# A change to a kernel

A Trainium2 kernel in Tile. Each change is traced through the code before it is run; then its result is given, and at the end why.

## The reference

~~~python
import numpy as np
import jax
import jax.numpy as jnp
def _softmax(x, axis=-1):
    return jax.nn.softmax(x, axis=axis)
def _gelu(x):
    return jax.nn.gelu(x, approximate=True)
def _silu(x):
    return jax.nn.silu(x)
def _sigmoid(x):
    return jax.nn.sigmoid(x)
def _layernorm(x, axis=-1, eps=1e-05):
    m = jnp.mean(x, axis=axis, keepdims=True)
    v = jnp.var(x, axis=axis, keepdims=True)
    return (x - m) / jnp.sqrt(v + eps)
def _scatter_add(tgt, idx, src, axis=0):
    return tgt.at[idx].add(src)
def _segment_sum(src, seg, n):
    return jax.ops.segment_sum(src, seg, n)
kernel_name = 'mk_adaln_ffn_d1_seqx_r4_c4f3bc'
def setup_inputs(seed: int=0):
    np.random.seed(seed)
    _w = jnp.asarray
    def _rec_inputs():
        import jax
        import jax.numpy as jnp
        _rk = jax.random.key(seed)
        x = -1.394e-06 + 0.9999 * jax.random.normal(jax.random.fold_in(_rk, 1), (8, 256, 512), jnp.float32)
        _lenS = 256 - jax.random.randint(jax.random.fold_in(_rk, 7), (8,), 0, max(1, 256 // 4) + 1, jnp.int32)
        _lenS2 = 256 - jax.random.randint(jax.random.fold_in(_rk, 8), (8,), 0, max(1, 256 // 4) + 1, jnp.int32)
        cond_2048 = -0.00499425 + 1.0058 * jax.random.normal(jax.random.fold_in(_rk, 11), (8, 512), jnp.float32)
        return (x, cond_2048)
    x, cond_2048 = _rec_inputs()
    def _L0_cond_setup():
        import jax, jax.numpy as jnp
        import numpy as np
        B, T, D = (16, 128, 512)
        key = jax.random.key(seed)
        k0, k1, k2, k3 = jax.random.split(key, 4)
        scale = 1.0 / np.sqrt(D)
        return {'initial_state': jax.random.normal(k0, (B, D), jnp.float32), 'inputs': jax.random.normal(k1, (B, T, D), jnp.float32), 'W_ih': jax.random.normal(k2, (D, 3 * D), jnp.float32) * scale, 'W_hh': jax.random.normal(k3, (D, 3 * D), jnp.float32) * scale, 'b_ih': jnp.zeros((3 * D,), jnp.float32), 'b_hh': jnp.zeros((3 * D,), jnp.float32)}
    _L0_cond_all = _L0_cond_setup()
    _L0_cond_in = {k: v for k, v in _L0_cond_all.items() if k in ('W_ih', 'W_hh', 'b_ih', 'b_hh')}
    del _L0_cond_all
    def _L0_ffn_setup():
        import jax, jax.numpy as jnp
        import numpy as np
        H = 512
        E = 8
        TOPK = 2
        I_MOE = 256
        I_SH = 1024
        def _silu_and_mul(gu):
            g, u = jnp.split(gu, 2, axis=-1)
            return jax.nn.silu(g) * u
        key = jax.random.key(seed)
        ks = jax.random.split(key, 6)
        s = lambda *sh: 1.0 / np.sqrt(sh[-2])
        hidden_states = jax.random.normal(ks[0], (2, 256, H), dtype=jnp.float32)
        w_gate = jax.random.normal(ks[1], (H, E), dtype=jnp.float32) * (1.0 / np.sqrt(H))
        w_gate_up = jax.random.normal(ks[2], (E, H, 2 * I_MOE), dtype=jnp.float32) * (1.0 / np.sqrt(H))
        w_down = jax.random.normal(ks[3], (E, I_MOE, H), dtype=jnp.float32) * (1.0 / np.sqrt(I_MOE))
        w_sh_gate_up = jax.random.normal(ks[4], (H, 2 * I_SH), dtype=jnp.float32) * (1.0 / np.sqrt(H))
        w_sh_down = jax.random.normal(ks[5], (I_SH, H), dtype=jnp.float32) * (1.0 / np.sqrt(I_SH))
        return {'hidden_states': hidden_states, 'w_gate': w_gate, 'w_gate_up': w_gate_up, 'w_down': w_down, 'w_sh_gate_up': w_sh_gate_up, 'w_sh_down': w_sh_down}
    _L0_ffn_all = _L0_ffn_setup()
    _L0_ffn_in = {k: v for k, v in _L0_ffn_all.items() if k in ('w_gate', 'w_gate_up', 'w_down', 'w_sh_gate_up', 'w_sh_down')}
    del _L0_ffn_all
    return {'x': x, 'cond_2048': cond_2048, 'L0_cond_W_ih': _L0_cond_in['W_ih'], 'L0_cond_W_hh': _L0_cond_in['W_hh'], 'L0_cond_b_ih': _L0_cond_in['b_ih'], 'L0_cond_b_hh': _L0_cond_in['b_hh'], 'L0_ffn_w_gate': _L0_ffn_in['w_gate'], 'L0_ffn_w_gate_up': _L0_ffn_in['w_gate_up'], 'L0_ffn_w_down': _L0_ffn_in['w_down'], 'L0_ffn_w_sh_gate_up': _L0_ffn_in['w_sh_gate_up'], 'L0_ffn_w_sh_down': _L0_ffn_in['w_sh_down']}
def reference(x, cond_2048, L0_cond_W_ih, L0_cond_W_hh, L0_cond_b_ih, L0_cond_b_hh, L0_ffn_w_gate, L0_ffn_w_gate_up, L0_ffn_w_down, L0_ffn_w_sh_gate_up, L0_ffn_w_sh_down):
    import jax
    import jax.numpy as jnp
    def _L0_cond_ref(initial_state, inputs, W_ih, W_hh, b_ih, b_hh):
        import jax, jax.numpy as jnp
        import numpy as np
        B, T, D = (16, 128, 512)
        def cell(h, x):
            gi = x @ W_ih + b_ih
            gh = h @ W_hh + b_hh
            i_r, i_z, i_n = jnp.split(gi, 3, axis=-1)
            h_r, h_z, h_n = jnp.split(gh, 3, axis=-1)
            r = jax.nn.sigmoid(i_r + h_r)
            z = jax.nn.sigmoid(i_z + h_z)
            n = jnp.tanh(i_n + r * h_n)
            h_new = (1.0 - z) * n + z * h
            return (h_new, h_new)
        xs = jnp.swapaxes(inputs, 0, 1)
        _, hs = jax.lax.scan(cell, initial_state, xs)
        return jnp.swapaxes(hs, 0, 1)
    def _L0_ffn_ref(hidden_states, w_gate, w_gate_up, w_down, w_sh_gate_up, w_sh_down):
        import jax, jax.numpy as jnp
        import numpy as np
        H = 512
        E = 8
        TOPK = 2
        I_MOE = 256
        I_SH = 1024
        def _silu_and_mul(gu):
            g, u = jnp.split(gu, 2, axis=-1)
            return jax.nn.silu(g) * u
        orig_shape = hidden_states.shape
        x = hidden_states.reshape(-1, orig_shape[-1])
        router_logits = x @ w_gate
        probs = jax.nn.softmax(router_logits, axis=-1)
        topk_w, topk_ids = jax.lax.top_k(probs, TOPK)
        topk_w = topk_w / jnp.sum(topk_w, axis=-1, keepdims=True)
        combine = jnp.sum(topk_w[..., None] * jax.nn.one_hot(topk_ids, E, dtype=x.dtype), axis=1)
        gu = jnp.einsum('th,ehf->etf', x, w_gate_up)
        act = _silu_and_mul(gu)
        eo = jnp.einsum('eti,eih->eth', act, w_down)
        routed = jnp.einsum('te,eth->th', combine, eo)
        shared = _silu_and_mul(x @ w_sh_gate_up) @ w_sh_down
        return (routed + shared).reshape(orig_shape)
    x = x + _L0_ffn_ref(_L0_cond_ref(cond_2048, x, L0_cond_W_ih, L0_cond_W_hh, L0_cond_b_ih, L0_cond_b_hh), L0_ffn_w_gate, L0_ffn_w_gate_up, L0_ffn_w_down, L0_ffn_w_sh_gate_up, L0_ffn_w_sh_down)
    return x
_drawn_inputs = setup_inputs
def setup_inputs(seed=0):
    import zlib
    import numpy as np
    out = dict(_drawn_inputs(seed))
    spreads = {'L0_cond_b_ih': (0.0, 0.1), 'L0_cond_b_hh': (0.0, 0.339)}
    factors = {}
    for name, (base, spread) in spreads.items():
        noise = np.random.default_rng([zlib.crc32(name.encode()), seed]).standard_normal(out[name].shape)
        drawn = base * np.exp(spread * noise) if base else spread * noise
        out[name] = jnp.asarray(drawn.astype(out[name].dtype))
    for name, factor in factors.items():
        out[name] = (out[name] * factor).astype(out[name].dtype)
    return out
~~~

## The kernel

This version passes the check below. Lines that stand in the diff are not repeated here, as marked.

~~~python
# ... lines 1 to 10 stand in the diff
PSUM = bass.MemoryType.PSUM
P = 128
# ... lines 13 to 18 stand in the diff
    tc: tile.TileContext,
    x: bass.AP,
    h0: bass.AP,
    w_ih: bass.AP,
    w_hh: bass.AP,
    b_ih: bass.AP,
    b_hh: bass.AP,
    w_gate: bass.AP,
    w_gate_up: bass.AP,
    w_down: bass.AP,
    w_sh_gate_up: bass.AP,
    w_sh_down: bass.AP,
    out: bass.AP,
):
    nc = tc.nc
    B, T, D = x.shape
    G3 = w_ih.shape[1]
    E = w_gate.shape[1]
    IM = w_down.shape[1]
    ISH = w_sh_down.shape[0]
# ... lines 39 to 84 stand in the diff
    h0v = h0.rearrange("b (q j i) -> b j q i", q=NQ, j=4)
    for j in range(4):
# ... lines 87 to 121 stand in the diff
        for q in range(NQ):
            nc.tensor.transpose(ps[:, q, :], x_tiles[k][:, q * P : (q + 1) * P], ident)
        xT = two.tile([P, NQ, P], F32, tag="xT", name=f"xT_{k}", bufs=1)
# ... lines 125 to 147 stand in the diff
    def open_gates(n):
        c, t = divmod(n, SC)
# ... lines 150 to 166 stand in the diff
                nc.tensor.matmul(
                    ps[32 * j : 32 * (j + 1), 0 : 3 * P].rearrange("p (a i) -> p a i", i=32),
                    hT[:, q, :],
                    whh_v[:, q, :, j, :],
                    start=False,
                    stop=(q == NQ - 1),
                    skip_group_check=True,
                )
        hf = h.rearrange("p q i -> p (q i)")
        rz = state.tile([P, 2 * P], F32, tag="rz", name=f"rz_{n}")
        nc.scalar.activation(rz, ps[:, 0 : 2 * P], AF.Sigmoid)
        nt = state.tile([P, P], F32, tag="nt", name=f"nt_{n}")
        nc.vector.tensor_tensor(nt, ps[:, 2 * P : 3 * P], rz[:, 0:P], ALU.mult)
        nc.vector.tensor_tensor(nt, seeds[c % NS][:, ts, 3 * P : 4 * P], nt, ALU.add)
        nn = state.tile([P, P], F32, tag="nn", name=f"nn_{n}")
        nc.scalar.activation(nn, nt, AF.Tanh)
        if n + 1 < T:
            open_gates(n + 1)
        omz = state.tile([P, P], F32, tag="omz", name=f"omz_{n}")
        nc.vector.tensor_scalar(omz, rz[:, P : 2 * P], -1.0, 1.0, ALU.mult, ALU.add)
        zh = state.tile([P, P], F32, tag="zh", name=f"zh_{n}")
        nc.vector.tensor_tensor(zh, rz[:, P : 2 * P], hf, ALU.mult)
        nc.vector.tensor_tensor(nn, omz, nn, ALU.mult)
        nc.vector.tensor_tensor(hf, nn, zh, ALU.add)
        transpose_state(n + 1)
        if t == 0:
            hc_of[k] = two.tile([P, NQ, P], F32, tag="hc", name=f"hc_{k}")
        nc.gpsimd.tensor_copy(
# ... lines 195 to 202 stand in the diff
            nc.tensor.matmul(ps, hc[:, q, :], wg[:, q, :], start=(q == 0), stop=(q == NQ - 1))
        lg = two.tile([P, E], F32, tag="lg", name=f"lg_{k}")
        nc.scalar.copy(lg, ps)
        of_j = lg.unsqueeze(1).broadcast_to([P, E, E])
        of_e = lg.unsqueeze(2).broadcast_to([P, E, E])
        gt = two.tile([P, E, E], F32, tag="gt", name=f"gt_{k}", bufs=1)
        eq = two.tile([P, E, E], F32, tag="eq", name=f"eq_{k}", bufs=1)
        nc.vector.tensor_tensor(gt, of_j, of_e, ALU.is_gt)
        nc.vector.tensor_tensor(eq, of_j, of_e, ALU.is_equal)
        nc.vector.tensor_tensor(eq, eq, before, ALU.mult)
# ... lines 213 to 323 stand in the diff
]
_OUTS = [((8, 256, 512), "float32")]
def kernel(**inputs):
    import numpy as _np
    import concourse.bacc as _bacc
    import concourse.tile as _tile
    from concourse import mybir as _mybir
    from concourse.bass_utils import run_bass_kernel_spmd as _run
    nc = _bacc.Bacc("TRN2", target_bir_lowering=False, num_devices=1)
    arrays, args = {}, []
    for name in _INS:
        a = _np.ascontiguousarray(inputs[name])
        arrays[f"in_{name}_dram"] = a
        args.append(nc.dram_tensor(f"in_{name}_dram", a.shape, _mybir.dt.from_np(a.dtype), kind="ExternalInput").ap())
    for i, (shape, dtype) in enumerate(_OUTS):
        dt = _mybir.dt.from_np(_np.dtype(dtype))
        args.append(nc.dram_tensor(f"out_{i}_dram", shape, dt, kind="ExternalOutput").ap())
    with _tile.TileContext(nc) as tc:
        kernel_body(tc, *args)
    r = _run(nc, [arrays], core_ids=[0])
    return r.results[0]["out_0_dram"]
~~~

## The check

Each version is built for the chip and then run in the instruction-level simulator with its race detector on. The run must end, and the outputs must be finite and agree with the reference within bounds. A version can fail by a data race, a semaphore race, a deadlock, NaN or inf, wrong values, a read of memory that it has not written, or a refusal by the build. The simulator fills memory that was never written with NaN and refuses most reads of bytes that still belong to an earlier tile. Tile gives a tile its slot at its first write; tiles of one tag take their slots in the order in which the code first writes them, while other ready work may be reordered; a deadlock over slots is found when the kernel is built.

## Change 1, to the kernel above

~~~diff
--- before.py
+++ after.py
@@ -1,10 +1,12 @@
+from collections import deque
 from contextlib import ExitStack
 import concourse.bass as bass
 import concourse.tile as tile
 from concourse import mybir
-from concourse.masks import make_identity
+from concourse.masks import make_identity, make_upper_triangular
 from concourse._compat import with_exitstack
 F32 = mybir.dt.float32
+I32 = mybir.dt.int32
 AF = mybir.ActivationFunctionType
 ALU = mybir.AluOpType
 AX = mybir.AxisListType
@@ -13,6 +15,7 @@
 TS = 16
 SC = 4
 NS = 2
+WINDOWS = (5, 5, 5)
 @with_exitstack
 def kernel_body(
     ctx: ExitStack,
@@ -39,46 +42,49 @@
     NQ = D // P
     NB = T // TS
     NSH = ISH // IM
-    NU = E + NSH
     NF = IM // P
     assert B * TS == P and D == 512 and G3 == 3 * D and IM == 256 and ISH % IM == 0
+    ends = [sum(WINDOWS[: w + 1]) for w in range(len(WINDOWS))]
+    assert ends[-1] < NB
+    WT = max(WINDOWS) * P
+    NT = (2 * WT - E) // P + E
+    NM = WT // P
+    n_tiles = [(2 * w * P - E) // P + E for w in WINDOWS]
+    def window_of(k):
+        return next((w for w, e in enumerate(ends) if k < e), None)
     const = ctx.enter_context(tc.tile_pool(name="const", bufs=1))
     wts = ctx.enter_context(tc.tile_pool(name="wts", bufs=1))
-    stream = ctx.enter_context(tc.tile_pool(name="stream", bufs=2))
-    xpool = ctx.enter_context(tc.tile_pool(name="xpool", bufs=4))
+    up_pool = ctx.enter_context(tc.tile_pool(name="up", bufs=2))
+    down_pool = ctx.enter_context(tc.tile_pool(name="down", bufs=3))
+    xpool = ctx.enter_context(tc.tile_pool(name="xpool", bufs=5))
+    one = ctx.enter_context(tc.tile_pool(name="one", bufs=1))
     state = ctx.enter_context(tc.tile_pool(name="state", bufs=1))
     two = ctx.enter_context(tc.tile_pool(name="two", bufs=2))
     three = ctx.enter_context(tc.tile_pool(name="three", bufs=3))
+    kept = ctx.enter_context(tc.tile_pool(name="kept", bufs=2 * max(WINDOWS) + 2))
     dram = ctx.enter_context(tc.tile_pool(name="dram", bufs=1, space=bass.MemoryType.DRAM))
+    dram2 = ctx.enter_context(tc.tile_pool(name="dram2", bufs=2, space=bass.MemoryType.DRAM))
     ps_gru = ctx.enter_context(tc.tile_pool(name="ps_gru", bufs=1, space=PSUM))
     ps_mm = ctx.enter_context(tc.tile_pool(name="ps_mm", bufs=3, space=PSUM))
     ps_t = ctx.enter_context(tc.tile_pool(name="ps_t", bufs=2, space=PSUM))
     ps_o = ctx.enter_context(tc.tile_pool(name="ps_o", bufs=1, space=PSUM))
+    ctx.enter_context(tc.manual_schedule())
     x_tiles = {}
     def load_x(k):
         xt = xpool.tile([P, D], F32, tag="x", name=f"x_{k}")
         for b in range(B):
             nc.sync.dma_start(xt[b * TS : (b + 1) * TS, :], x[b, k * TS : (k + 1) * TS, :])
         x_tiles[k] = xt
-    def load_w_ih(g, k):
-        t = stream.tile([P, NQ, D], F32, tag="stream", name=f"wih_{k}_{g}")
-        nc.sync.dma_start(t, w_ih[:, g * D : (g + 1) * D].rearrange("(q p) n -> p q n", p=P))
-        return t
-    def load_w_sh(c, k):
-        t = stream.tile([P, NQ, 2, IM], F32, tag="stream", name=f"wsh_{k}_{c}")
-        src = w_sh_gate_up.rearrange("(q p) (two c f) -> p q two c f", p=P, two=2, f=IM)
-        for two_i in range(2):
-            nc.sync.dma_start(t[:, :, two_i, :], src[:, :, two_i, c, :])
-        return t.rearrange("p q two f -> p q (two f)")
     load_x(0)
+    wih = wts.tile([P, NQ, G3], F32, name="wih")
+    for g in range(3):
+        nc.sync.dma_start(
+            wih[:, :, g * D : (g + 1) * D],
+            w_ih[:, g * D : (g + 1) * D].rearrange("(q p) n -> p q n", p=P),
+        )
     bias = const.tile([P, G3], F32, name="bias")
     nc.gpsimd.dma_start(bias, b_ih.partition_broadcast(P))
-    gi = const.tile([P, 4, 4, P], F32, name="gi")
-    gi_dram = [dram.tile([P, 4, 4 * P], F32, name=f"gid_{i}") for i in range(2)]
-    seeds = [const.tile([P, SC, 4 * P], F32, name=f"seeds_{i}") for i in range(NS)]
-    for sd in seeds:
-        nc.gpsimd.memset(sd, 0.0)
-    bias_h = stream.tile([P, G3], F32, tag="stream", name="bias_h")
+    bias_h = up_pool.tile([P, G3], F32, tag="wu", name="bias_h")
     nc.gpsimd.dma_start(bias_h, b_hh.partition_broadcast(P))
     h = state.tile([P, NQ, 32], F32, name="h")
     nc.vector.memset(h, 0.0)
@@ -87,35 +93,61 @@
         nc.gpsimd.dma_start(h[32 * j : 32 * j + B], h0v[:, j])
     whh = wts.tile([P, NQ, G3], F32, name="whh")
     for q in range(NQ):
-        nc.scalar.dma_start(whh[:, q, :], w_hh[q * P : (q + 1) * P, :])
+        nc.sync.dma_start(whh[:, q, :], w_hh[q * P : (q + 1) * P, :])
+    load_x(1)
     wg = wts.tile([P, NQ, E], F32, name="wg")
-    nc.scalar.dma_start(wg, w_gate.rearrange("(q p) e -> p q e", p=P))
-    w_up, w_dn = [], []
-    wshd = w_sh_down.rearrange("(c f p) n -> c p f n", p=P, f=NF)
-    for u in range(NU):
-        t = wts.tile([P, NF, D], F32, name=f"wdn_{u}")
-        if u < E:
-            wu = wts.tile([P, NQ, 2 * IM], F32, name=f"wup_{u}")
-            nc.scalar.dma_start(wu, w_gate_up[u].rearrange("(q p) n -> p q n", p=P))
-            w_up.append(wu)
-            nc.scalar.dma_start(t, w_down[u].rearrange("(f p) n -> p f n", p=P))
-        else:
-            nc.scalar.dma_start(t, wshd[u - E])
-        w_dn.append(t)
+    wsu = [wts.tile([P, NQ, 2, IM], F32, name=f"wsu_{c}") for c in range(NSH)]
+    wsd = [wts.tile([P, NF, D], F32, name=f"wsd_{c}") for c in range(NSH)]
+    def load_shared():
+        nc.sync.dma_start(wg, w_gate.rearrange("(q p) e -> p q e", p=P))
+        up = w_sh_gate_up.rearrange("(q p) (two c f) -> p q two c f", p=P, two=2, f=IM)
+        down = w_sh_down.rearrange("(c f p) n -> c p f n", p=P, f=NF)
+        for c in range(NSH):
+            for two_i in range(2):
+                nc.sync.dma_start(wsu[c][:, :, two_i, :], up[:, :, two_i, c, :])
+            nc.sync.dma_start(wsd[c], down[c])
     ident = const.tile([P, P], F32, name="ident")
     make_identity(nc, ident)
+    tri = const.tile([P, P], F32, name="tri")
+    make_upper_triangular(nc, tri, val=1.0, diag=False)
+    ones = const.tile([P, P], F32, name="ones")
+    nc.gpsimd.memset(ones, 1.0)
     before = const.tile([P, E, E], F32, name="before")
-    nc.vector.memset(before, 0.0)
-    for e in range(1, E):
-        nc.vector.memset(before[:, e, 0:e], 1.0)
-    nc.vector.tensor_tensor(bias[:, 0 : 2 * D], bias[:, 0 : 2 * D], bias_h[:, 0 : 2 * D], ALU.add)
+    upto = const.tile([P, E, E], F32, name="upto")
+    nc.gpsimd.memset(before, 0.0)
+    nc.gpsimd.memset(upto, 0.0)
+    for e in range(E):
+        if e:
+            nc.gpsimd.memset(before[:, e, 0:e], 1.0)
+        nc.gpsimd.memset(upto[:, e, 0 : e + 1], 1.0)
+    def counting(name, step, n, channel=0):
+        i = const.tile([P, n], I32, name=f"{name}_i")
+        nc.gpsimd.iota(i, [[step, n]], base=0, channel_multiplier=channel)
+        f = const.tile([P, n], F32, name=name)
+        nc.vector.tensor_copy(f, i)
+        return f
+    part = counting("part", 0, 1, channel=1)
+    first_row = counting("first_row", WT, E)
+    tile_no = counting("tile_no", 1, NT)
+    tile_row = counting("tile_row", P, NT)
+    full = counting("full", P, NM)
+    seeds = [const.tile([P, SC, 4 * P], F32, name=f"seeds_{i}") for i in range(NS)]
+    for sd in seeds:
+        nc.gpsimd.memset(sd, 0.0)
+    gi = const.tile([P, 4, 4, P], F32, name="gi")
+    gi_dram = [dram.tile([P, 4, 4 * P], F32, name=f"gid_{i}") for i in range(2)]
+    nc.vector.tensor_tensor(
+        bias[:, 0 : 2 * D], bias[:, 0 : 2 * D], bias_h[:, 0 : 2 * D], ALU.add
+    )
     nc.vector.tensor_copy(
         gi[:, :, 2, :].rearrange("p j (q i) -> p j q i", i=32),
         bias_h[:, 2 * D : G3].rearrange("p (q j i) -> p j q i", j=4, i=32),
     )
     banks = [ps_gru.tile([P, 4 * P], F32, name=f"gates_{i}") for i in range(2)]
     for ps in banks:
-        nc.tensor.matmul(ps[:, 0 : 3 * P], seeds[0][:, 0, 0:P], bias[:, 0 : 3 * P], start=True, stop=True)
+        nc.tensor.matmul(
+            ps[:, 0 : 3 * P], seeds[0][:, 0, 0:P], bias[:, 0 : 3 * P], start=True, stop=True
+        )
     xT_of = {}
     def transpose_x(k):
         ps = ps_t.tile([P, NQ, P], F32, tag="tp", name=f"xTp_{k}")
@@ -125,23 +157,37 @@
         nc.scalar.copy(xT, ps)
         xT_of[k] = xT
     def project(k, g):
-        w = load_w_ih(g, k)
-        ps = ps_mm.tile([P, D], F32, tag="mm", name=f"gip_{k}_{g}")
-        for q in range(NQ):
-            nc.tensor.matmul(ps, xT_of[k][:, q, :], w[:, q, :], start=(q == 0), stop=(q == NQ - 1))
-        nc.vector.tensor_tensor(
-            gi[:, :, (0, 1, 3)[g], :].rearrange("p j (q i) -> p j q i", i=32),
-            ps.rearrange("p (q j i) -> p j q i", j=4, i=32),
-            bias[:, g * D : (g + 1) * D].rearrange("p (q j i) -> p j q i", j=4, i=32),
-            ALU.add,
-        )
-        if g == 2:
-            nc.sync.dma_start(
-                gi_dram[k % 2].rearrange("p j n -> p (j n)"),
-                gi.rearrange("p j a n -> p (j a n)"),
+        box = {}
+        def piece(q):
+            if q == 0:
+                box["ps"] = ps_mm.tile([P, D], F32, tag="mm", name=f"gip_{k}_{g}")
+            ps = box["ps"]
+            nc.tensor.matmul(
+                ps,
+                xT_of[k][:, q, :],
+                wih[:, q, g * D : (g + 1) * D],
+                start=(q == 0),
+                stop=(q == NQ - 1),
             )
+            if q < NQ - 1:
+                return
+            nc.vector.tensor_tensor(
+                gi[:, :, (0, 1, 3)[g], :].rearrange("p j (q i) -> p j q i", i=32),
+                ps.rearrange("p (q j i) -> p j q i", j=4, i=32),
+                bias[:, g * D : (g + 1) * D].rearrange("p (q j i) -> p j q i", j=4, i=32),
+                ALU.add,
+            )
+            if g == 2:
+                nc.sync.dma_start(
+                    gi_dram[k % 2].rearrange("p j n -> p (j n)"),
+                    gi.rearrange("p j a n -> p (j a n)"),
+                )
+                projected.add(k)
+        return [(MM, lambda q=q: piece(q)) for q in range(NQ)]
+    projected = set()
     def load_seeds(c):
         k, o = divmod(c * SC, TS)
+        assert k in projected
         src = gi_dram[k % 2].rearrange("(b t) j n -> b j t n", t=TS)
         for j in range(4):
             nc.sync.dma_start(seeds[c % NS][32 * j : 32 * j + B], src[:, j, o : o + SC, :])
@@ -150,17 +196,15 @@
         nc.scalar.copy(banks[n % 2][:, 0 : 3 * P], seeds[c % NS][:, t, 0 : 3 * P])
     hT_of = {}
     def transpose_state(n):
-        hT = two.tile([P, NQ, 32], F32, tag="hT", name=f"hT_{n}")
-        nc.vector.transpose(
-            hT.rearrange("p q b -> p (q b)"), h.rearrange("p q i -> p (q i)")
-        )
+        hT = three.tile([P, NQ, 32], F32, tag="hT", name=f"hT_{n}")
+        nc.vector.transpose(hT.rearrange("p q b -> p (q b)"), h.rearrange("p q i -> p (q i)"))
         hT_of[n] = hT
     whh_v = whh.rearrange("p q (a j i) -> p q a j i", j=4, i=32)
     hc_of = {}
     def step(n):
         k, t = divmod(n, TS)
+        c, ts = divmod(n, SC)
         ps = banks[n % 2]
-        c, ts = divmod(n, SC)
         hT = hT_of.pop(n)
         for q in range(NQ):
             for j in range(4):
@@ -195,8 +239,9 @@
             hc_of[k].rearrange("p q (b t) -> p q b t", t=TS)[:, :, :, t],
             hT_of[n + 1][:, :, 0:B],
         )
-    comb_of = {}
-    def route(k):
+    MM, TR = 0.86, 0.12
+    chosen, weight_of, comb_of, slots_of, count_of, rows_of = {}, {}, {}, {}, {}, {}
+    def choose(k):
         hc = hc_of[k]
         ps = ps_mm.tile([P, E], F32, tag="mm", name=f"lgp_{k}")
         for q in range(NQ):
@@ -213,111 +258,380 @@
         nc.vector.tensor_tensor(gt, gt, eq, ALU.add)
         rank = two.tile([P, E], F32, tag="rank", name=f"rank_{k}")
         nc.vector.tensor_reduce(rank, gt, AX.X, ALU.add)
-        first = two.tile([P, E], F32, tag="first", name=f"first_{k}")
-        second = two.tile([P, E], F32, tag="second", name=f"second_{k}")
-        nc.vector.tensor_scalar(first, rank, 0.0, None, ALU.is_equal)
-        nc.vector.tensor_scalar(second, rank, 1.0, None, ALU.is_equal)
+        ch = two.tile([P, 2, E], F32, tag="ch", name=f"ch_{k}")
+        for i in range(2):
+            nc.vector.tensor_scalar(ch[:, i, :], rank, float(i), None, ALU.is_equal)
+        chosen[k] = ch
         gap8 = two.tile([P, E], F32, tag="gap8", name=f"gap8_{k}")
-        nc.vector.tensor_tensor(gap8, first, second, ALU.subtract)
+        nc.vector.tensor_tensor(gap8, ch[:, 0, :], ch[:, 1, :], ALU.subtract)
         nc.vector.tensor_tensor(gap8, gap8, lg, ALU.mult)
         gap = two.tile([P, 1], F32, tag="gap", name=f"gap_{k}")
         nc.vector.tensor_reduce(gap, gap8, AX.X, ALU.add)
-        w2 = two.tile([P, 2], F32, tag="w2", name=f"w2_{k}")
+        w2 = kept.tile([P, 2], F32, tag="w2", name=f"w2_{k}")
         nc.scalar.activation(w2[:, 0:1], gap, AF.Sigmoid)
         nc.scalar.activation(w2[:, 1:2], gap, AF.Sigmoid, scale=-1.0)
-        comb = two.tile([P, E], F32, tag="comb", name=f"comb_{k}")
-        nc.vector.tensor_scalar(comb, first, w2[:, 0:1], None, ALU.mult)
-        nc.vector.scalar_tensor_tensor(comb, second, w2[:, 1:2], comb, ALU.mult, ALU.add)
+        weight_of[k] = w2
+    def combine_weights(k):
+        ch, w2 = chosen.pop(k), weight_of.pop(k)
+        comb = two.tile([P, E], F32, tag="comb", name=f"comb_{k}", bufs=1)
+        nc.vector.tensor_scalar(comb, ch[:, 0, :], w2[:, 0:1], None, ALU.mult)
+        nc.vector.scalar_tensor_tensor(comb, ch[:, 1, :], w2[:, 1:2], comb, ALU.mult, ALU.add)
         comb_of[k] = comb
-    po_of = {}
-    def unit_stages(k, order, u):
-        box = {}
-        def up():
-            w = w_up[u] if u < E else load_w_sh(u - E, k)
-            hc = hc_of[k]
-            ps = ps_mm.tile([P, 2 * IM], F32, tag="mm", name=f"gu_{k}_{u}")
-            for q in range(NQ):
-                nc.tensor.matmul(ps, hc[:, q, :], w[:, q, :], start=(q == 0), stop=(q == NQ - 1))
-            act = three.tile([P, IM], F32, tag="act", name=f"act_{k}_{u}")
-            nc.scalar.activation(act, ps[:, 0:IM], AF.Sigmoid)
-            if u < E:
-                nc.vector.scalar_tensor_tensor(
-                    act, ps[:, 0:IM], comb_of[k][:, u : u + 1], act, ALU.mult, ALU.mult
-                )
-            else:
-                nc.vector.tensor_tensor(act, ps[:, 0:IM], act, ALU.mult)
+    def give_rows(k):
+        w = window_of(k)
+        ch = chosen.pop(k)
+        any_ = two.tile([P, E], F32, tag="any", name=f"any_{k}")
+        nc.vector.tensor_tensor(any_, ch[:, 0, :], ch[:, 1, :], ALU.add)
+        new = w not in count_of
+        if new:
+            count_of[w] = two.tile([P, E], F32, tag="count", name=f"count_{w}")
+            rows_of[w] = dram2.tile([E * WT + P, D], F32, tag="rows", name=f"rows_{w}")
+        ps = ps_mm.tile([P, E], F32, tag="mm", name=f"posp_{k}")
+        nc.tensor.matmul(ps, tri, any_, start=True, stop=new)
+        if not new:
+            nc.tensor.matmul(ps, ones, count_of[w], start=False, stop=True)
+        row = two.tile([P, E], F32, tag="row", name=f"row_{k}")
+        nc.vector.tensor_tensor(row, ps, first_row, ALU.add)
+        nc.vector.tensor_tensor(ch, ch, row.unsqueeze(1).broadcast_to([P, 2, E]), ALU.mult)
+        slf = two.tile([P, 2], F32, tag="slf", name=f"slf_{k}")
+        nc.vector.tensor_reduce(slf, ch, AX.X, ALU.add)
+        sl = kept.tile([P, 2], I32, tag="sl", name=f"sl_{k}")
+        nc.vector.tensor_copy(sl, slf)
+        slots_of[k] = sl
+        if new:
+            nc.vector.tensor_copy(count_of[w], any_)
+        else:
+            nc.vector.tensor_tensor(count_of[w], count_of[w], any_, ALU.add)
+    def send_rows(k):
+        hc = hc_of[k]
+        ps = ps_t.tile([P, D], F32, tag="tp", name=f"hrp_{k}")
+        for q in range(NQ):
+            nc.tensor.transpose(ps[:, q * P : (q + 1) * P], hc[:, q, :], ident)
+        hr = one.tile([P, NQ, P], F32, tag="hr", name=f"hr_{k}")
+        nc.scalar.copy(hr, ps.rearrange("t (p q) -> t q p", q=NQ))
+        for i in range(2):
+            nc.gpsimd.indirect_dma_start(
+                out=rows_of[window_of(k)][:, :],
+                out_offset=bass.IndirectOffsetOnAxis(ap=slots_of[k][:, i : i + 1], axis=0),
+                in_=hr.rearrange("t q p -> t (q p)"),
+                in_offset=None,
+            )
+    index_of = {}
+    def lay_tiles(w):
+        ps = ps_mm.tile([P, E], F32, tag="mm", name=f"cntp_{w}")
+        nc.tensor.matmul(ps, ones, count_of[w], start=True, stop=True)
+        more = two.tile([P, E, NM], F32, tag="more", name=f"more_{w}", bufs=1)
+        cnt = two.tile([P, E], F32, tag="cnt", name=f"cnt_{w}", bufs=1)
+        nc.vector.tensor_copy(cnt, ps)
+        nc.vector.tensor_tensor(
+            more,
+            cnt.unsqueeze(2).broadcast_to([P, E, NM]),
+            full.unsqueeze(1).broadcast_to([P, E, NM]),
+            ALU.is_gt,
+        )
+        nt = two.tile([P, E], F32, tag="nte", name=f"nte_{w}", bufs=1)
+        nc.vector.tensor_reduce(nt, more, AX.X, ALU.add)
+        ee = two.tile([P, E, E], F32, tag="ee", name=f"ee_{w}", bufs=1)
+        nc.vector.tensor_tensor(ee, upto, nt.unsqueeze(1).broadcast_to([P, E, E]), ALU.mult)
+        cum = two.tile([P, E], F32, tag="cum", name=f"cum_{w}", bufs=1)
+        nc.vector.tensor_reduce(cum, ee, AX.X, ALU.add)
+        past = two.tile([P, NT, E], F32, tag="past", name=f"past_{w}", bufs=1)
+        nc.vector.tensor_tensor(
+            past,
+            cum.unsqueeze(1).broadcast_to([P, NT, E]),
+            tile_no.unsqueeze(2).broadcast_to([P, NT, E]),
+            ALU.is_le,
+        )
+        ex = two.tile([P, NT], F32, tag="ex", name=f"ex_{w}", bufs=1)
+        nc.vector.tensor_reduce(ex, past, AX.X, ALU.add)
+        nc.vector.tensor_tensor(past, past, nt.unsqueeze(1).broadcast_to([P, NT, E]), ALU.mult)
+        rw = two.tile([P, NT], F32, tag="rw", name=f"rw_{w}", bufs=1)
+        nc.vector.tensor_reduce(rw, past, AX.X, ALU.add)
+        nc.vector.scalar_tensor_tensor(rw, rw, -float(P), tile_row, ALU.mult, ALU.add)
+        nc.vector.scalar_tensor_tensor(rw, ex, float(WT), rw, ALU.mult, ALU.add)
+        nc.vector.tensor_scalar(rw, rw, float(E * WT), part, ALU.min, ALU.add)
+        nc.vector.tensor_scalar(ex, ex, float(E - 1), float(P), ALU.min, ALU.mult)
+        nc.vector.tensor_scalar(ex, ex, part, None, ALU.add)
+        ix = two.tile([P, 2, NT], I32, tag="ix", name=f"ix_{w}")
+        nc.vector.tensor_copy(ix[:, 0, :], rw)
+        nc.vector.tensor_copy(ix[:, 1, :], ex)
+        index_of[w] = ix
+    rows_up = w_gate_up.rearrange("e (p q) n -> (e p) (q n)", q=NQ)
+    rows_down = w_down.rearrange("e (p f) n -> (e p) (f n)", f=NF)
+    po_of, results_of = {}, {}
+    def gated(ps, act, box, weight=None):
+        nc.scalar.activation(act, ps[:, 0:IM], AF.Sigmoid)
+        if weight is None:
+            nc.vector.tensor_tensor(act, ps[:, 0:IM], act, ALU.mult)
+        else:
+            nc.vector.scalar_tensor_tensor(act, ps[:, 0:IM], weight, act, ALU.mult, ALU.mult)
+        if box.get("turned"):
+            final = three.tile([P, IM], F32, tag="act2", name="act2", bufs=2)
+            nc.vector.tensor_tensor(
+                final.rearrange("t (f p) -> t p f", f=NF),
+                ps[:, IM : 2 * IM].rearrange("t (p f) -> t p f", f=NF),
+                act.rearrange("t (p f) -> t p f", f=NF),
+                ALU.mult,
+            )
+            box["act"] = final
+        else:
             nc.vector.tensor_tensor(act, ps[:, IM : 2 * IM], act, ALU.mult)
             box["act"] = act
+    def unit(name, box, lhs, w_up, w_down_, weight, done, before_=None):
+        def up(q):
+            if q == 0:
+                box["ps"] = ps_mm.tile([P, 2 * IM], F32, tag="mm", name=f"gu_{name}")
+            nc.tensor.matmul(box["ps"], lhs(q), w_up(q), start=(q == 0), stop=(q == NQ - 1))
+            if q == NQ - 1:
+                act = three.tile([P, IM], F32, tag="act", name=f"act_{name}")
+                gated(box["ps"], act, box, weight and weight())
         def turn():
-            ps = ps_t.tile([P, NF, P], F32, tag="tp", name=f"actTp_{k}_{u}")
+            ps = ps_t.tile([P, NF, P], F32, tag="tp", name=f"actTp_{name}")
             for f in range(NF):
                 nc.tensor.transpose(ps[:, f, :], box["act"][:, f * P : (f + 1) * P], ident)
-            actT = two.tile([P, NF, P], F32, tag="actT", name=f"actT_{k}_{u}")
+            actT = two.tile([P, NF, P], F32, tag="actT", name=f"actT_{name}")
             nc.scalar.copy(actT, ps)
             box["actT"] = actT
-        def down():
-            if order == 0:
+        def down(f):
+            done(f, box["actT"][:, f, :], w_down_(f))
+        return (
+            [(NQ * TR, before_)] if before_ else [],
+            [(MM, lambda q=q: up(q)) for q in range(NQ)],
+            [(NF * TR, turn)],
+            [(MM, lambda f=f: down(f)) for f in range(NF)],
+        )
+    def into_block(k, order, n):
+        def done(f, lhs, rhs):
+            if order == 0 and f == 0:
                 po_of[k] = ps_o.tile([P, D], F32, tag="po", name=f"po_{k}")
-            for f in range(NF):
-                nc.tensor.matmul(
-                    po_of[k],
-                    box["actT"][:, f, :],
-                    w_dn[u][:, f, :],
-                    start=(order == 0 and f == 0),
-                    stop=(order == NU - 1 and f == NF - 1),
-                )
-            if order == NU - 1:
+            last = order == n - 1 and f == NF - 1
+            nc.tensor.matmul(po_of[k], lhs, rhs, start=(order == 0 and f == 0), stop=last)
+            if last:
                 xt = x_tiles.pop(k)
                 nc.vector.tensor_tensor(xt, po_of.pop(k), xt, ALU.add)
-                for b in range(B):
-                    nc.gpsimd.dma_start(
-                        out[b, k * TS : (k + 1) * TS, :], xt[b * TS : (b + 1) * TS, :]
+                if window_of(k) is None:
+                    store(k, xt)
+                else:
+                    sum_dram[k] = dram.tile([P, D], F32, name=f"sum_{k}")
+                    nc.sync.dma_start(sum_dram[k][:, :], xt)
+        return done
+    sum_dram = {}
+    def store(k, xt):
+        for b in range(B):
+            nc.sync.dma_start(out[b, k * TS : (k + 1) * TS, :], xt[b * TS : (b + 1) * TS, :])
+    def shared_unit(k, c, n):
+        return unit(
+            f"s{c}_{k}",
+            {},
+            lambda q: hc_of[k][:, q, :],
+            lambda q: wsu[c][:, q].rearrange("p two f -> p (two f)"),
+            lambda f: wsd[c][:, f, :],
+            None,
+            into_block(k, c, n),
+        )
+    def dense_unit(k, e, n):
+        box = {}
+        def fetch():
+            box["wu"] = up_pool.tile([P, NQ, 2 * IM], F32, tag="wu", name=f"wue_{e}")
+            box["wd"] = down_pool.tile([P, NF, D], F32, tag="wd", name=f"wde_{e}")
+            nc.sync.dma_start(box["wu"], w_gate_up[e].rearrange("(q p) n -> p q n", p=P))
+            nc.sync.dma_start(box["wd"], w_down[e].rearrange("(f p) n -> p f n", p=P))
+        fetches.append((box, fetch))
+        return unit(
+            f"e{e}_{k}",
+            box,
+            lambda q: hc_of[k][:, q, :],
+            lambda q: box["wu"][:, q, :],
+            lambda f: box["wd"][:, f, :],
+            lambda: comb_of[k][:, e : e + 1],
+            into_block(k, NSH + e, n),
+            before_=lambda: next_fetch(box),
+        )
+    fetches = deque()
+    def next_fetch(box=None):
+        if box is None:
+            fetched = [b for b, _ in fetches if "wu" in b]
+            if not fetches or fetched:
+                return
+            fetches[0][1]()
+            return
+        while fetches and fetches[0][0] is not box:
+            raise AssertionError("order of units")
+        fetches.popleft()
+        if fetches:
+            fetches[0][1]()
+    def tile_unit(w, i):
+        box = {"turned": True}
+        def fetch():
+            ix = index_of[w]
+            box["xr"] = two.tile([P, D], F32, tag="xr", name=f"xr_{w}_{i}")
+            box["wu"] = up_pool.tile([P, NQ, 2 * IM], F32, tag="wu", name=f"wut_{w}_{i}")
+            box["wd"] = down_pool.tile([P, NF, D], F32, tag="wd", name=f"wdt_{w}_{i}")
+            for dst, src, at in (
+                (box["xr"], rows_of[w][:, :], ix[:, 0, i : i + 1]),
+                (box["wu"].rearrange("p q n -> p (q n)"), rows_up, ix[:, 1, i : i + 1]),
+                (box["wd"].rearrange("p f n -> p (f n)"), rows_down, ix[:, 1, i : i + 1]),
+            ):
+                nc.gpsimd.indirect_dma_start(
+                    out=dst,
+                    out_offset=None,
+                    in_=src,
+                    in_offset=bass.IndirectOffsetOnAxis(ap=at, axis=0),
+                )
+        def before_():
+            ps = ps_t.tile([P, NQ, P], F32, tag="tp", name=f"xrTp_{w}_{i}")
+            for q in range(NQ):
+                nc.tensor.transpose(ps[:, q, :], box["xr"][:, q * P : (q + 1) * P], ident)
+            xrT = one.tile([P, NQ, P], F32, tag="xrT", name=f"xrT_{w}_{i}")
+            nc.scalar.copy(xrT, ps)
+            box["xrT"] = xrT
+            next_fetch(box)
+        def done(f, lhs, rhs):
+            if f == 0:
+                box["y"] = ps_mm.tile([P, D], F32, tag="mm", name=f"yp_{w}_{i}")
+            nc.tensor.matmul(box["y"], lhs, rhs, start=(f == 0), stop=(f == NF - 1))
+            if f == NF - 1:
+                y = one.tile([P, D], F32, tag="y", name=f"y_{w}_{i}")
+                nc.vector.tensor_copy(y, box["y"])
+                if w not in results_of:
+                    results_of[w] = dram2.tile(
+                        [E * WT + P, D], F32, tag="results", name=f"results_{w}"
                     )
-        return up, turn, down
-    waiting = []
-    def advance(stages=None):
+                nc.gpsimd.indirect_dma_start(
+                    out=results_of[w][:, :],
+                    out_offset=bass.IndirectOffsetOnAxis(
+                        ap=index_of[w][:, 0, i : i + 1], axis=0
+                    ),
+                    in_=y,
+                    in_offset=None,
+                )
+        fetches.append((box, fetch))
+        return unit(
+            f"t{i}_{w}",
+            box,
+            lambda q: box["xrT"][:, q, :],
+            lambda q: box["wu"][:, q, :],
+            lambda f: box["wd"][:, f, :],
+            None,
+            done,
+            before_=before_,
+        )
+    def collect(k):
+        box = {}
+        def gather():
+            box["x"] = two.tile([P, D], F32, tag="sum", name=f"sumx_{k}")
+            nc.sync.dma_start(box["x"], sum_dram[k][:, :])
+            for i in range(2):
+                box[i] = one.tile([P, D], F32, tag=f"got{i}", name=f"got{i}_{k}")
+                nc.gpsimd.indirect_dma_start(
+                    out=box[i],
+                    out_offset=None,
+                    in_=results_of[window_of(k)][:, :],
+                    in_offset=bass.IndirectOffsetOnAxis(ap=slots_of[k][:, i : i + 1], axis=0),
+                )
+        def add():
+            xt, w2 = box["x"], weight_of.pop(k)
+            for i in range(2):
+                nc.vector.scalar_tensor_tensor(
+                    xt, box[i], w2[:, i : i + 1], xt, ALU.mult, ALU.add
+                )
+            store(k, xt)
+        return gather, add
+    queue = deque()
+    pipe = []
+    def feed(stages):
+        for u in list(pipe):
+            queue.extend(u.pop(0))
+            if not u:
+                pipe.remove(u)
         if stages is not None:
-            waiting.append(list(stages))
-        for w in waiting:
-            w.pop(0)()
-        waiting[:] = [w for w in waiting if w]
-    ffn_order = [E, 0, 1, E + 1, 2, 3, E + 2, 4, 5, E + 3, 6, 7]
-    def window_units(k):
-        ffn = []
-        if k > 0:
-            ffn = [unit_stages(k - 1, o, u) for o, u in enumerate(ffn_order)]
-        if k + 1 < NB:
-            for g, at in zip(range(3), (2, 5, 8)):
-                ffn.insert(min(at, len(ffn)), (lambda g=g: project(k + 1, g),))
-        return ffn
+            before_, up, turn, down = stages
+            queue.extend(before_)
+            queue.extend(up)
+            pipe.append([turn, down])
+    def fill():
+        while queue:
+            queue.popleft()[1]()
+    later = deque()
+    def then(work):
+        queue.append((0.0, work))
     transpose_x(0)
     for g in range(3):
-        project(0, g)
-    load_x(1)
+        for _, work in project(0, g):
+            work()
     transpose_state(0)
     for c in range(NS):
         load_seeds(c)
     open_gates(0)
-    for k in range(NB + 1):
-        units = window_units(k)
-        if k < NB:
-            for t in range(TS):
-                n = k * TS + t
-                step(n)
-                if (n + 1) % SC == 0 and (n + 1) // SC + NS - 1 < T // SC:
-                    load_seeds((n + 1) // SC + NS - 1)
-                if t == 0:
-                    if k + 1 < NB:
-                        transpose_x(k + 1)
-                    if k > 0:
-                        route(k - 1)
-                if t == TS // 2 and k + 2 < NB:
-                    load_x(k + 2)
-                advance(units.pop(0) if units else None)
-        else:
-            route(k - 1)
-            while units or waiting:
-                advance(units.pop(0) if units else None)
+    load_shared()
+    tiles = deque()
+    for k in range(NB):
+        if k + 1 < NB:
+            queue.append((NQ * TR, lambda k=k: transpose_x(k + 1)))
+        if k > 0:
+            queue.append((0.3, lambda k=k: choose(k - 1)))
+            queue.append((0.2, lambda k=k: give_rows(k - 1)))
+            queue.append((NQ * TR, lambda k=k: send_rows(k - 1)))
+        opens = k in ends
+        if opens:
+            w = ends.index(k)
+            queue.append((0.1, lambda w=w: lay_tiles(w)))
+            last = k + (WINDOWS[w + 1] if w + 1 < len(WINDOWS) else 1)
+            assert not tiles
+            tiles.extend(tile_unit(w, i) for i in range(n_tiles[w]))
+            dense = [dense_unit(NB - 1, e, NSH + E) for e in range(E)] if last == NB else []
+        n_now = -(-len(tiles) // (last - k)) if tiles else 0
+        mine = [tiles.popleft() for _ in range(n_now)]
+        others = [project(k + 1, g) for g in range(3)] if k + 1 < NB else []
+        if k > 0:
+            others += [shared_unit(k - 1, c, NSH) for c in range(NSH)]
+        order = []
+        for n, u in enumerate(others):
+            order.append(u)
+            upto_now = (n + 1) * len(mine) // len(others)
+            if not opens:
+                order += mine[sum(any(o is m for m in mine) for o in order) : upto_now]
+        if opens:
+            order += mine
+        for u in order:
+            if opens and u is others[-1]:
+                then(next_fetch)
+            if isinstance(u, list):
+                queue.extend(u)
+            else:
+                feed(u)
+        if mine and not tiles:
+            for _ in range(2):
+                feed(None)
+            for kk in range(ends[w] - WINDOWS[w], ends[w]):
+                then(lambda kk=kk: later.extend(collect(kk)))
+        total = sum(cost for cost, _ in queue)
+        done = 0.0
+        for t in range(TS):
+            n = k * TS + t
+            step(n)
+            if (n + 1) % SC == 0 and (n + 1) // SC + NS - 1 < T // SC:
+                load_seeds((n + 1) // SC + NS - 1)
+            if t == TS // 2 and k + 2 < NB:
+                load_x(k + 2)
+            if later:
+                later.popleft()()
+            target = total * min(1.0, (t + 1) / (TS if k else TS - SC - 1))
+            while queue and done < target:
+                cost, work = queue.popleft()
+                work()
+                done += cost
+        fill()
+    k = NB - 1
+    choose(k)
+    combine_weights(k)
+    next_fetch()
+    for u in [*(shared_unit(k, c, NSH + E) for c in range(NSH)), *dense, None, None]:
+        if later:
+            later.popleft()()
+        feed(u)
+        fill()
+    assert not later and not fetches and not pipe
 _INS = [
     "x", "cond_2048", "L0_cond_W_ih", "L0_cond_W_hh", "L0_cond_b_ih", "L0_cond_b_hh",
     "L0_ffn_w_gate", "L0_ffn_w_gate_up", "L0_ffn_w_down", "L0_ffn_w_sh_gate_up", "L0_ffn_w_sh_down",
~~~

### Trace

1. The hunks, in order.
- Imports `make_upper_triangular`, `I32`; `WINDOWS = (5, 5, 5)`.
- Constants `ends`, `WT`, `NT`, `NM`, `n_tiles`. Pools `up` (2), `down` (3), `xpool` (5), `one`, `kept` (12), `dram2` (2); `stream` removed; `tc.manual_schedule()`; resident `wih`; `bias_h` moves to tag `wu`.
- Routed expert weights no longer resident; `wsu`, `wsd` resident; constants `tri`, `ones`, `upto`, five iota tables; seeds memset moved.
- `project` split into pieces on tag `mm`; `hT` moves to `three`.
- `route` split into `choose`, `combine_weights`, `give_rows`, `send_rows`, `lay_tiles`; DRAM tiles `rows`, `results`, `sum_k`; indirect scatters and gathers; `tile_unit`, `dense_unit`, `collect`; a new work queue and main loop.

2. Numbers. B=8, T=256, TS=16, NB=16, NQ=4, NF=2, NSH=4, E=8. `ends`=[5,10,15], and 15<16 holds. WT=640, NM=5, NT=(1280-8)//128+8=17, `n_tiles`=[17,17,17]. `rows` and `results` have E*WT+P=5248 rows. A window makes 1280 assignments; the sum of ceil(count/128) over 8 experts is at most (1280+8*127)//128=17, so NT suffices.

3. SBUF bytes per partition. `wih` 24576, `whh` 24576, `wsu` 4×8192=32768, `wsd` 4×4096=16384, `wu` 2×8192=16384, `wd` 3×4096=12288, `x` 5×2048=10240, `bias` 6144, `gi` 8192, `seeds` 16384, `one` 5×2048=10240; `state` about 3.5 KiB; `two` about 2+4+4+4+2 KiB plus about 3 KiB of small tiles; `three` 1.5+3+2 KiB; small constants about 3 KiB. The named items make 178176 B (174 KiB), the rest about 32 KiB, so about 206 KiB against roughly 208. Bytes of the rest: `state` 3584; xT 2048, hc 4096, xr 4096, sum 4096, actT 2048; `three` 1536+3072+2048=6656; ident, tri, ones 1536; before, upto 512; gt, eq, ee 768; past 544; ix 320; more 160; kept 24×32=768; wg 128; tables about 580; small `two` tags about 960. That is about 32900, total about 211100, under about 208 KiB (about 212,800) by roughly 1.7 KiB. It fits, narrowly. PSUM: two gate banks, 3 `mm`, 2 `tp`, 1 `po` = 8.

4. Names before use. `MM` is read when `project` is called, after `MM, TR = 0.86, 0.12` has run; `projected` likewise. At k=0 `tiles` is empty, so `last` is not evaluated. `dense` is set at k=15, where `last`=15+1=16=NB. `assert k in projected`: `load_seeds(4)` runs at n=11, t=11; for k=0 the target reaches `total` at t=10 (divisor 16-4-1=11), so block 1 is projected by then. For k≥1 the projections stand first in `order`. At k=6, `mine` has 3 tiles and `others` 7 entries, so `upto_now` is 0,0,1 over the three projections and they are queued before any tile; they finish well before t=11.

5. Seeds and banks. The memset of `seeds` is still written before the priming matmul `seeds[0][:, 0, 0:P]` with `start=True`; the order that the passing version depends on is retained by those printed lines.

6. `give_rows`. `matmul(ps, tri, any_)` with a strict upper triangle gives ps[m,e] = number of tokens p<m that chose e; `ones` against `count_of[w]` adds earlier blocks. `first_row`=e*640. Each expert's rows are therefore e*640 .. e*640+count_e-1, unique, and count_e ≤ 640. The scatter in `send_rows` writes exactly those rows of `rows_of[w]`: 1280 of 5248 rows per window.

7. Who writes the other rows? `rows_of[w] = dram2.tile([E * WT + P, D], ...)` is allocated in `give_rows`, and its only writer is the indirect DMA in `send_rows` with `slots_of[k][:, i : i + 1]`. No memset and no plain DMA names it. Rows past count_e in each expert's region are unwritten, and rows 5120..5247 can never be written, since the largest slot is 7*640+639=5119.

8. Which rows does `tile_unit.fetch` read? In `lay_tiles`, for tile i, `ex` counts experts with cum ≤ i, and `rw` = ex*640 + (i - tiles before)*128, then `min(rw, 5120) + part`. Example with counts near 1280/8=160: each expert needs 2 tiles, cum=[2,4,...,16]. Tile 0: ex=0, rows 0..127, all written. Tile 1: ex=0, rows 128..255, of which only 128..159 were scattered; rows 160..255 were never written. Tile 16: ex=8, rw=5120, rows 5120..5247, none written. Can any routing avoid this? 17 tiles read 17×128=2176 rows and only 1280 are written, and distinct used tiles read distinct rows while unused tiles read the spare rows, so unwritten rows are read for every input. The gather `(box["xr"], rows_of[w][:, :], ix[:, 0, i : i + 1])` has no bound or mask. For w=0 this happens in block k=5, where `then(next_fetch)` fetches tile 0 and `before_` of tile 0 fetches tile 1.

9. Following those bytes. Never-written memory holds NaN in the simulator, and no earlier tile owns the bytes. The gather copies NaN rows into `xr`; `nc.tensor.transpose(ps[:, q, :], box["xr"][...], ident)` carries them to PSUM; `nc.scalar.copy(xrT, ps)` and `matmul(box["ps"], lhs(q), w_up(q))` give NaN in the pad tokens' partitions; `nc.scalar.activation(act, ps[:, 0:IM], AF.Sigmoid)` and the down matmul carry it into `y` and `results`. If the transpose only moves data, NaN stays in pad rows, and `collect` gathers only rows in `slots_of[k]`, so `out` would stay finite. NaN still appears on the way, in compute operands. The Trainium skill's page "TensorE: Matmul & The Clock Gate" describes a transpose as a matmul with the identity; were it summed over tokens, NaN×0 would spread to real tokens as well. In addition the source operand of the very first gather is the whole of `rows_of[0][:, :]`, three quarters of it NaN.

10. Layouts. `hr[t,q,p]` = ps[t, p*4+q], so after the transpose `xrT[p,q]` holds feature p*4+q, matching `rows_up` "(p q)". `final` column f*128+p holds act column p*2+f, matching `rows_down` "(p f)". `ex`=min(ex,7)*128+part ≤ 1023, in range of 1024 rows. These agree.

11. Scatter of `y`. Indices rw+part are unique within one DMA. Unused tiles all write 5120..5247 in separate DMAs on one tile, a write-after-write that Tile tracks on `results_of[w][:, :]`.

12. Slots. `wu` has 2: `bias_h` is released after the `gi` copy; a fetch for unit n+1 is traced in `before_` of unit n while unit n-1's up matmuls were traced earlier. `wd` has 3, since a down lags two feeds. `kept` holds `w2`, `sl` for up to two windows plus two, 12. `rows` for w=2 starts at k=11, after window 0's last fetch at k=9. `mm`: at most a projection or `gu` and a `y` are open, within 3. No cycle is visible; what `manual_schedule` does the Trainium skill does not say.

13. Weighing. The build should pass with about 2 KiB of SBUF to spare, and no race or deadlock was found. The certain defect, for every input and schedule, is step 8: the gathers read rows of `rows_of[0]` that nothing wrote. Those bytes are DRAM filled with NaN, not bytes of an earlier tile, so the expected first sign is NaN entering `xr` and the engines behind it in block 5. A refusal of the read itself is the second possibility, and a pass remains possible if NaN in pad rows is tolerated. The forecast is NaN on the way.

Verdict before the run: it produces NaN or inf (chance of passing: 24 in 100).

### Result

The version produced NaN or inf.

~~~text
NonfiniteError: rows_0_913 has 44544 nan elements, 67.96875% of the runs that the gather moves
~~~

## Trying a fix

Step 8 found it: 44544 elements are 87 rows of 512, and 87/128 is 67.96875%, so one gather from `rows_0_913` met 87 unscattered rows. Every `rows` tile needs finite bytes throughout before its scatters; filling at allocation covers partial and spare tiles in all windows.

~~~diff
--- before.py
+++ after.py
@@ -287,4 +287,6 @@
             count_of[w] = two.tile([P, E], F32, tag="count", name=f"count_{w}")
             rows_of[w] = dram2.tile([E * WT + P, D], F32, tag="rows", name=f"rows_{w}")
+            for r in range(0, E * WT + P, P):
+                nc.sync.dma_start(rows_of[w][r : r + P, :], bias[:, 0:D])
         ps = ps_mm.tile([P, E], F32, tag="mm", name=f"posp_{k}")
         nc.tensor.matmul(ps, tri, any_, start=True, stop=new)
~~~

5248 rows are 41 groups of 128, so the fills cover each tile exactly, and the scatters overwrite the real rows after them. `bias` is finite and resident, so no SBUF is added; padded results are never collected. New risks are 123 DMAs and their ordering before the indirect scatters. Faults in later gathers or in `collect`, hidden so far, weigh more than these. Chance of passing: 77 in 100.

The patched version passed the check.

The run confirms that 41 fills of 128 rows per window leave no gathered row undefined; the patched version was not run on a chip. It cures the fault, since each gather now reads defined bytes. Pad rows hold `bias` values, and their results go only to rows that `collect` does not gather. A window's first scatter must now wait for its fills. No other printed place needs mending.

## Why change 1 failed

The rule comes from the check and the message: unwritten memory holds NaN, and the gather is stopped when the rows it moves hold NaN. Before the change nothing was scattered or gathered: each routed expert ran on all 128 tokens of a block, straight from `hc_of[k]`, with weights in `comb`, so no row could be missing.

Harm on a chip is unsettled. `collect` reads only rows in `slots_of[k]`, and whether a NaN pad row stays apart in the transpose was not tested.

The trace in hindsight. The forecast of the first change was right. Steps 7 and 8 decided it: 2176 rows gathered, 1280 written. Step 4 is false at "For k≥1 the projections stand first in `order`", "At k=6, `mine` has 3 tiles" and "0,0,1": k=5 takes ceil(17/5)=4, k=6 takes ceil(13/4)=4, `upto_now` is 0,1,1, and one tile is queued before the third projection. The failing run settles that the build fits, that the check stops at the gather, before any engine reads the `xr` that it would fill, and that it counts only the moved rows, not the whole source that step 9 raised. So step 9 is false at "NaN still appears on the way, in compute operands", and step 13 at "and the engines behind it" as the first sign. Step 9's doubt on the transpose stays open, since the patched version feeds it no NaN. Step 6 rested on the unprinted `make_upper_triangular` and step 12 left `manual_schedule` unknown; the patched version passed with both as they were, and no second fault showed.

To carry over. When a change scatters a data-dependent number of rows into a DRAM tile and gathers them back in blocks of fixed size, count rows written against rows read, and check that every row that a gather moves, pad rows and spare rows included, is written before that gather.
